# Re-timing the attention phase of a four-stage fused block: input load queue, when the next batch's normalisation is issued, and how the query projection leaves PSUM

A Trainium2 kernel in Tile, reviewed for correctness before it was run.

## The reference

~~~python
import numpy as np
import jax
import jax.numpy as jnp
def _softmax(x, axis=-1):
    return jax.nn.softmax(x, axis=axis)
def _gelu(x):
    return jax.nn.gelu(x, approximate=True)
def _silu(x):
    return jax.nn.silu(x)
def _sigmoid(x):
    return jax.nn.sigmoid(x)
def _layernorm(x, axis=-1, eps=1e-05):
    m = jnp.mean(x, axis=axis, keepdims=True)
    v = jnp.var(x, axis=axis, keepdims=True)
    return (x - m) / jnp.sqrt(v + eps)
def _scatter_add(tgt, idx, src, axis=0):
    return tgt.at[idx].add(src)
def _segment_sum(src, seg, n):
    return jax.ops.segment_sum(src, seg, n)
kernel_name = 'mk_flamingo_gated_d2_seqx_r4_57d6a2'
def setup_inputs(seed: int=0):
    np.random.seed(seed)
    _w = jnp.asarray
    def _rec_inputs():
        import jax
        import jax.numpy as jnp
        _rk = jax.random.key(seed)
        x = -0.000125 + 0.9999 * jax.random.normal(jax.random.fold_in(_rk, 1), (8, 512, 512), jnp.float32)
        _lenS = 512 - jax.random.randint(jax.random.fold_in(_rk, 7), (8,), 0, max(1, 512 // 4) + 1, jnp.int32)
        _lenS2 = 64 - jax.random.randint(jax.random.fold_in(_rk, 8), (8,), 0, max(1, 64 // 4) + 1, jnp.int32)
        _ctx_2048P = jax.random.normal(jax.random.fold_in(_rk, 11), (8, 16, 512), jnp.float32)
        _ctx_2048c = jax.random.dirichlet(jax.random.fold_in(_rk, 511), 0.3 * jnp.ones((16,), jnp.float32), (8, 64))
        _ctx_2048t = jnp.einsum('bsk,bkd->bsd', _ctx_2048c, _ctx_2048P)
        _ctx_2048t = _ctx_2048t * jax.lax.rsqrt(jnp.mean(jnp.square(_ctx_2048t)) + 1e-12) * 0.953939
        ctx_2048 = -1.52775e-05 + 0.999936 * (_ctx_2048t + 0.3 * jax.random.normal(jax.random.fold_in(_rk, 611), (8, 64, 512), jnp.float32))
        _validS = jnp.arange(512)[None, :] < _lenS[:, None]
        _validS2 = jnp.arange(64)[None, :] < _lenS2[:, None]
        _causal = jnp.tril(jnp.ones((512, 512), dtype=bool))
        mask_BxS2_bk0 = jnp.logical_not(jnp.broadcast_to(_validS2[:, :], (8, 64)))
        _g = jax.random.normal(jax.random.fold_in(_rk, 9001), (2, 2), jnp.float32)
        _g = jnp.sign(_g) * jnp.maximum(jnp.abs(_g), 1.0) + (_g == 0) * 1.0
        g_xattn = _g[0]
        g_ffn = _g[1]
        return (x, ctx_2048, mask_BxS2_bk0, g_xattn, g_ffn)
    x, ctx_2048, mask_BxS2_bk0, g_xattn, g_ffn = _rec_inputs()
    def _L0_xattn_setup():
        import jax, jax.numpy as jnp
        import numpy as np
        EPS = 1e-06
        NUM_HEADS = 16
        def _feature_map(x):
            return jnp.where(x > 0, x + 1.0, jnp.exp(x))
        key = jax.random.key(seed)
        ks = jax.random.split(key, 7)
        B, L, S, D = (4, 1024, 1024, 512)
        sc = 1.0 / np.sqrt(D)
        return {'query': jax.random.normal(ks[0], (B, L, D), jnp.float32), 'kv': jax.random.normal(ks[1], (B, S, D), jnp.float32), 'Wq': jax.random.normal(ks[2], (D, D), jnp.float32) * sc, 'Wg': jax.random.normal(ks[3], (D, D), jnp.float32) * sc, 'bg': jnp.ones((D,), jnp.float32), 'Wkv': jax.random.normal(ks[4], (2 * D, D), jnp.float32) * sc, 'Wo': jax.random.normal(ks[5], (D, D), jnp.float32) * sc}
    _L0_xattn_all = _L0_xattn_setup()
    _L0_xattn_in = {k: v for k, v in _L0_xattn_all.items() if k in ('Wq', 'Wg', 'bg', 'Wkv', 'Wo')}
    del _L0_xattn_all
    def _L0_ffn_setup():
        import jax, jax.numpy as jnp
        import numpy as np
        L, N, E, H, K = (512, 8, 512, 2048, 8)
        key = jax.random.key(seed)
        ks = jax.random.split(key, 6)
        return {'x': jax.random.normal(ks[0], (L, N, E), dtype=jnp.float32), 'proj1': jax.random.normal(ks[1], (H, E), dtype=jnp.float32) * 0.02, 'proj1_bias': jax.random.normal(ks[2], (H,), dtype=jnp.float32) * 0.02, 'proj2': jax.random.normal(ks[3], (E, H), dtype=jnp.float32) * 0.02, 'proj2_bias': jax.random.normal(ks[4], (E,), dtype=jnp.float32) * 0.02, 'gate_w': jax.random.normal(ks[5], (E, K), dtype=jnp.float32)}
    _L0_ffn_all = _L0_ffn_setup()
    _L0_ffn_in = {k: v for k, v in _L0_ffn_all.items() if k in ('proj1', 'proj1_bias', 'proj2', 'proj2_bias', 'gate_w')}
    del _L0_ffn_all
    def _L1_xattn_setup():
        import jax, jax.numpy as jnp
        import numpy as np
        key = jax.random.key(seed)
        k1, k2, k3 = jax.random.split(key, 3)
        B, S, D, M = (8, 512, 512, 128)
        hidden_states = jax.random.normal(k1, (B, S, D), dtype=jnp.float32)
        memory_tokens = jax.random.normal(k2, (B, M, D), dtype=jnp.float32)
        memory_mask = jax.random.randint(k3, (B, M), 0, 2).astype(jnp.bool_)
        return {'hidden_states': hidden_states, 'memory_tokens': memory_tokens, 'memory_mask': memory_mask}
    _L1_xattn_all = _L1_xattn_setup()
    _L1_xattn_in = {k: v for k, v in _L1_xattn_all.items() if k in ()}
    del _L1_xattn_all
    def _L1_ffn_setup():
        import jax, jax.numpy as jnp
        import numpy as np
        TOP_K = 8
        NUM_GROUPS = 8
        key = jax.random.key(seed)
        ks = jax.random.split(key, 6)
        T_B, T_S, H, I, E, G = (1, 512, 512, 192, 32, NUM_GROUPS)
        hidden_states = jax.random.normal(ks[0], (T_B, T_S, H), dtype=jnp.float32)
        gate_weight = jax.random.normal(ks[1], (E, H), dtype=jnp.float32) * 0.02
        gate_up_proj = jax.random.normal(ks[2], (E, 2 * I, H), dtype=jnp.float32) * 0.02
        down_proj = jax.random.normal(ks[3], (E, H, I), dtype=jnp.float32) * 0.02
        merge_groups = jax.random.randint(ks[4], (E,), 0, G, dtype=jnp.int64)
        merge_groups = merge_groups.at[:G].set(jnp.arange(G, dtype=jnp.int64))
        dominant_experts = jax.random.randint(ks[5], (G,), 0, E, dtype=jnp.int64)
        return {'hidden_states': hidden_states, 'gate_weight': gate_weight, 'gate_up_proj': gate_up_proj, 'down_proj': down_proj, 'merge_groups': merge_groups, 'dominant_experts': dominant_experts}
    _L1_ffn_all = _L1_ffn_setup()
    _L1_ffn_in = {k: v for k, v in _L1_ffn_all.items() if k in ('gate_weight', 'gate_up_proj', 'down_proj', 'merge_groups', 'dominant_experts')}
    del _L1_ffn_all
    return {'x': x, 'ctx_2048': ctx_2048, 'mask_BxS2_bk0': mask_BxS2_bk0, 'g_xattn': g_xattn, 'g_ffn': g_ffn, 'L0_xattn_Wq': _L0_xattn_in['Wq'], 'L0_xattn_Wg': _L0_xattn_in['Wg'], 'L0_xattn_bg': _L0_xattn_in['bg'], 'L0_xattn_Wkv': _L0_xattn_in['Wkv'], 'L0_xattn_Wo': _L0_xattn_in['Wo'], 'L0_ffn_proj1': _L0_ffn_in['proj1'], 'L0_ffn_proj1_bias': _L0_ffn_in['proj1_bias'], 'L0_ffn_proj2': _L0_ffn_in['proj2'], 'L0_ffn_proj2_bias': _L0_ffn_in['proj2_bias'], 'L0_ffn_gate_w': _L0_ffn_in['gate_w'], 'L1_ffn_gate_weight': _L1_ffn_in['gate_weight'], 'L1_ffn_gate_up_proj': _L1_ffn_in['gate_up_proj'], 'L1_ffn_down_proj': _L1_ffn_in['down_proj'], 'L1_ffn_merge_groups': _L1_ffn_in['merge_groups'], 'L1_ffn_dominant_experts': _L1_ffn_in['dominant_experts']}
def reference(x, ctx_2048, mask_BxS2_bk0, g_xattn, g_ffn, L0_xattn_Wq, L0_xattn_Wg, L0_xattn_bg, L0_xattn_Wkv, L0_xattn_Wo, L0_ffn_proj1, L0_ffn_proj1_bias, L0_ffn_proj2, L0_ffn_proj2_bias, L0_ffn_gate_w, L1_ffn_gate_weight, L1_ffn_gate_up_proj, L1_ffn_down_proj, L1_ffn_merge_groups, L1_ffn_dominant_experts):
    import jax
    import jax.numpy as jnp
    def _L0_xattn_ref(query, kv, Wq, Wg, bg, Wkv, Wo):
        import jax, jax.numpy as jnp
        import numpy as np
        EPS = 1e-06
        NUM_HEADS = 16
        def _feature_map(x):
            return jnp.where(x > 0, x + 1.0, jnp.exp(x))
        B, L, D = query.shape
        S = kv.shape[1]
        H = NUM_HEADS
        hd = D // H
        q = query @ Wq.T
        gate = jax.nn.sigmoid(query @ Wg.T + bg)
        kvp = kv @ Wkv.T
        k, v = jnp.split(kvp, 2, axis=-1)
        q = _feature_map(q.reshape(B, L, H, hd).transpose(0, 2, 1, 3))
        k = _feature_map(k.reshape(B, S, H, hd).transpose(0, 2, 1, 3))
        v = v.reshape(B, S, H, hd).transpose(0, 2, 1, 3)
        kv_summary = jnp.einsum('bhsd,bhse->bhde', k, v)
        k_sum = k.sum(axis=-2)
        z = 1.0 / (jnp.einsum('bhld,bhd->bhl', q, k_sum)[..., None] + EPS)
        attn = jnp.einsum('bhld,bhde->bhle', q, kv_summary) * z
        attn = attn.transpose(0, 2, 1, 3).reshape(B, L, D)
        out = attn * gate @ Wo.T
        return out
    def _L0_ffn_ref(x, proj1, proj1_bias, proj2, proj2_bias, gate_w):
        import jax, jax.numpy as jnp
        import numpy as np
        L, N, E, H, K = (512, 8, 512, 2048, 8)
        dst = jnp.argmax(jnp.einsum('lne,ek->lnk', x, gate_w), axis=-1)
        h = jax.nn.gelu(jnp.einsum('lne,he->lnh', x, proj1) + proj1_bias, approximate=False)
        out = jnp.einsum('lnh,eh->lne', h, proj2) + proj2_bias
        del dst
        return out
    def _L1_xattn_ref(hidden_states, memory_tokens, memory_mask):
        import jax, jax.numpy as jnp
        import numpy as np
        B, S, D = hidden_states.shape
        scale = 1.0 / jnp.sqrt(jnp.asarray(D, hidden_states.dtype))
        scores = jnp.einsum('bsd,bmd->bsm', hidden_states, memory_tokens) * scale
        neg_inf = jnp.asarray(-1e+30, scores.dtype)
        scores = jnp.where(memory_mask[:, None, :], scores, neg_inf)
        attn = jax.nn.softmax(scores, axis=-1)
        readout = jnp.einsum('bsm,bmd->bsd', attn, memory_tokens)
        valid_b = jnp.any(memory_mask, axis=-1)
        out = jnp.where(valid_b[:, None, None], readout, jnp.zeros_like(readout))
        return out
    def _L1_ffn_ref(hidden_states, gate_weight, gate_up_proj, down_proj, merge_groups, dominant_experts):
        import jax, jax.numpy as jnp
        import numpy as np
        TOP_K = 8
        NUM_GROUPS = 8
        B, S, H = hidden_states.shape
        G = dominant_experts.shape[0]
        x = hidden_states.reshape(-1, H)
        logits = jnp.einsum('th,eh->te', x, gate_weight)
        probs = jax.nn.softmax(logits.astype(jnp.float32), axis=-1).astype(logits.dtype)
        top_val, top_idx = jax.lax.top_k(probs, TOP_K)
        top_val = top_val / jnp.sum(top_val, axis=-1, keepdims=True)
        sel_group = merge_groups[top_idx]
        onehot = jax.nn.one_hot(sel_group, G, dtype=top_val.dtype)
        w_tg = jnp.einsum('tk,tkg->tg', top_val, onehot)
        gu = gate_up_proj[dominant_experts]
        dn = down_proj[dominant_experts]
        h = jnp.einsum('th,goh->tgo', x, gu)
        gate, up = jnp.split(h, 2, axis=-1)
        act = jax.nn.silu(gate) * up
        y = jnp.einsum('tgi,ghi->tgh', act, dn)
        out = jnp.einsum('tg,tgh->th', w_tg, y)
        return out.reshape(B, S, H)
    x = x + jnp.tanh(g_xattn[0]) * _L0_xattn_ref(_layernorm(x, axis=-1), ctx_2048, L0_xattn_Wq, L0_xattn_Wg, L0_xattn_bg, L0_xattn_Wkv, L0_xattn_Wo)
    x = x + jnp.tanh(g_ffn[0]) * _L0_ffn_ref(_layernorm(x, axis=-1), L0_ffn_proj1, L0_ffn_proj1_bias, L0_ffn_proj2, L0_ffn_proj2_bias, L0_ffn_gate_w)
    x = x + jnp.tanh(g_xattn[1]) * _L1_xattn_ref(_layernorm(x, axis=-1), ctx_2048, mask_BxS2_bk0)
    x = x + jnp.tanh(g_ffn[1]) * _L1_ffn_ref(_layernorm(x, axis=-1), L1_ffn_gate_weight, L1_ffn_gate_up_proj, L1_ffn_down_proj, L1_ffn_merge_groups, L1_ffn_dominant_experts)
    return x
_drawn_inputs = setup_inputs
def setup_inputs(seed=0):
    import zlib
    import numpy as np
    out = dict(_drawn_inputs(seed))
    spreads = {'g_ffn': (-1.0, 0.6), 'L0_xattn_bg': (1.0, 0.6)}
    factors = {'L0_xattn_Wq': 7.965,
     'L0_ffn_proj1_bias': 8.0,
     'L0_ffn_proj2_bias': 4.607,
     'L1_ffn_gate_weight': 8.0,
     'L1_ffn_gate_up_proj': 5.568,
     'L1_ffn_down_proj': 5.603}
    for name, (base, spread) in spreads.items():
        noise = np.random.default_rng([zlib.crc32(name.encode()), seed]).standard_normal(out[name].shape)
        drawn = base * np.exp(spread * noise) if base else spread * noise
        out[name] = jnp.asarray(drawn.astype(out[name].dtype))
    for name, factor in factors.items():
        out[name] = (out[name] * factor).astype(out[name].dtype)
    return out
~~~

## The kernel before

This version passed the check below.

Parts that the change does not touch are left out, as marked.

~~~python
import math
from contextlib import ExitStack
from types import SimpleNamespace
import concourse.bass as bass
import concourse.tile as tile
from concourse import mybir
from concourse._compat import with_exitstack
from concourse.bass import ds, ts
from concourse.masks import make_identity
F32 = mybir.dt.float32
I32 = mybir.dt.int32
U8 = mybir.dt.uint8
BF16 = mybir.dt.bfloat16
AF = mybir.ActivationFunctionType
ALU = mybir.AluOpType
AX = mybir.AxisListType
PSUM = bass.MemoryType.PSUM
P = 128
B, S, D = 8, 512, 512
M = 64
NT = S // P
NC = D // P
HD = 32
DFF = 2048
NF = DFF // P
E, G, I = 32, 8, 192
NJ = G * I // P
LN_EPS = 1e-5
ATT_EPS = 1e-6
NEG = 1e30
H2 = 256
class Ordered:
    def __init__(self, tc, name, on):
        self._tc, self._engine, self._name, self._on = tc, getattr(tc.nc, name), name, on
    def __getattr__(self, name):
        f = getattr(self._engine, name)
        if self._name not in self._on:
            return f
        def call(*args, **kw):
# ... lines 40 to 68 left out
):
    in_order = {"tensor", "vector", "scalar", "gpsimd", "sync"}
    nc = SimpleNamespace(**{e: Ordered(tc, e, in_order) for e in in_order})
    stack = ctx.enter_context
    const = stack(tc.tile_pool(name="const", bufs=1))
    work = stack(tc.tile_pool(name="work", bufs=2))
    small = stack(tc.tile_pool(name="small", bufs=2))
    dram = stack(tc.tile_pool(name="dram", bufs=1, space=bass.MemoryType.DRAM))
    phase = ExitStack()
    awork = phase.enter_context(tc.tile_pool(name="attention", bufs=1))
    first = ExitStack()
    start = first.enter_context(tc.tile_pool(name="start", bufs=1))
    ps = phase.enter_context(tc.tile_pool(name="ps", bufs=4, space=PSUM))
    kvp = first.enter_context(tc.tile_pool(name="kvp", bufs=2, space=PSUM))
    bank = {"ps": ps}
    def psum(name):
        return bank["ps"].tile([P, 512], F32, tag="ps", name=name)
    def acc_bank(name):
        return bank["acc"].tile([P, 2, H2], F32, tag="acc", name=name)
    def temp(name):
        return work.tile([P, 512], F32, tag="t2", name=name, bufs=8)
    def halves(t):
        return t.rearrange("p (n t) -> p n t", t=H2)
    RING = 16
    def ring(name):
        return work.tile([P, 2, H2], F32, tag="ring", name=name, bufs=RING)
    xs = {}
    between = {
        (ph, b): dram.tile([P, NT, D], F32, tag=f"x_{ph}_{b}", name=f"x_{ph}_{b}")
        for ph in ("ff0", "ff1")
        for b in range(B)
    }
    def load_x(ph, b):
        if ph == "xa0" and b % 4 == 3:
            t = awork.tile([P, NT, D], F32, tag="x4", name=f"x_{ph}{b}")
        else:
            t = work.tile([P, NT, D], F32, tag="x", name=f"x_{ph}{b}", bufs=3)
        if ph == "xa0":
            src = x[ts(b, S), :].rearrange("(t p) d -> p t d", p=P)
        else:
            src = between[ph, b]
        nc.sync.dma_start(out=t, in_=src)
        xs[ph, b] = t
    stores = []
    def flush():
        while stores:
            store_x(*stores.pop(0))
    def store_x(ph, b):
        t = xs.pop((ph, b))
        if ph == "ff1":
            for i in range(NT):
                nc.sync.dma_start(out=out[ds(b * S + i * P, P), :], in_=t[:, i, :])
        else:
            nc.scalar.dma_start(out=between[{"xa0": "ff0", "ff0": "ff1"}[ph], b], in_=t)
    ctx_pairs = [start.tile([P, D], F32, tag=f"ctx{n}", name=f"ctx2_{n}") for n in range(B // 2)]
    w_kv = {}
    def load_ctx(pair):
        nc.sync.dma_start(out=ctx_pairs[pair], in_=ctx_in[ts(pair, P), :])
    def load_kv(what, at):
        for c in range(NC):
            t = ring(f"w_{what}{c}").rearrange("p n f -> p (n f)")
            nc.sync.dma_start(out=t, in_=wkv[ts(c, P), at : at + D])
            w_kv[what, c] = t
    load_ctx(0)
    load_ctx(1)
    load_kv("k", 0)
    load_kv("v", D)
    load_x("xa0", 0)
    load_ctx(2)
    load_ctx(3)
    zeros = start.tile([P, P], F32, tag="zeros", name="zeros")
    nc.vector.memset(zeros, 0.0)
    idle = psum("idle")
    for _ in range(6):
        nc.tensor.matmul(idle[:, 0:P], lhsT=zeros, rhs=zeros, start=True, stop=True)
    ident = const.tile([P, P], F32, tag="ident", name="ident")
    make_identity(tc.nc, ident)
    heads = awork.tile([P, HD], F32, tag="heads", name="heads")
# ... lines 147 to 149 left out
    neg_half = const.tile([P, NT], F32, tag="neg_half", name="neg_half")
    nc.vector.memset(neg_half, -0.5)
    bg_sb = const.tile([P, NC], F32, tag="bg", name="bg_sb")
    for c in range(NC):
        nc.gpsimd.dma_start(out=bg_sb[ts(c, HD), :], in_=bg.rearrange("(h e) c -> c e h", e=HD)[c])
    gates_in = const.tile([P, 4], F32, tag="gates_in", name="gates_in")
    nc.gpsimd.dma_start(out=gates_in[:, 0:2], in_=g_xattn.partition_broadcast(P))
    nc.gpsimd.dma_start(out=gates_in[:, 2:4], in_=g_ffn.partition_broadcast(P))
    bg_half = const.tile([P, NC], F32, tag="bgh", name="bg_half")
    gates = const.tile([P, 4], F32, tag="gates", name="gates")
    gates_half = const.tile([P, 4], F32, tag="gates_half", name="gates_half")
    gate_xa0, gate_xa1, gate_ff0 = gates_half[:, 0:1], gates[:, 1:2], gates[:, 2:3]
    gate_ff1 = gates_half[:, 3:4]
    GATE = {"xa0": gate_xa0, "ff0": gate_ff0, "ff1": gate_ff1}
# ... lines 164 to 177 left out
    def combine(eng, w):
        for _ in combining(eng, w):
            pass
    def open_attention(name):
        t = awork.tile([P, 7, 2, H2], F32, tag=name, name=name)
        return [t[:, k] for k in range(7)]
    w_q, w_g, w_o = (open_attention(n) for n in ("w_q", "w_g", "w_o"))
    for half in range(2):
        for j in range(2):
            rows = wq.rearrange("(c p) f -> p c f", p=P)
            nc.sync.dma_start(out=w_q[2 * half + j], in_=rows[:, ts(half, 2), ts(j, H2)])
    raw_g = []
    for c in range(NC):
        raw_g.append(ring(f"raw_g{c}").rearrange("p n f -> p (n f)"))
        nc.sync.dma_start(out=raw_g[c], in_=wg[ts(c, P), :])
    rows = wo.rearrange("(c h e) f -> c h e f", c=NC, h=NC)
    for j in range(2):
        for h in range(NC):
            nc.sync.dma_start(out=w_o[2 * (h // 2) + j][:, h % 2, :], in_=rows[:, h, :, ts(j, H2)])
    load_x("xa0", 1)
    def order_gate():
        for c in range(NC):
            t = raw_g[c].rearrange("p (c h e) -> p h c e", c=NC, h=NC)
            for j in range(2):
                dst = w_g[2 * (c // 2) + j][:, c % 2, :].rearrange("p (h c e) -> p h c e", h=2, c=NC)
                nc.scalar.copy(dst, t[:, ts(j, 2)])
        combine(nc.gpsimd, w_g)
        combine(nc.gpsimd, w_o)
    store = {
        (ph, kind, i, q): dram.tile([P, 2, H2], F32, tag=f"{ph}_{kind}{i}_{q}", name=f"{ph}_{kind}{i}_{q}")
        for ph, kind, n in (("ff0", "up", 4), ("ff0", "down", 4), ("ff1", "up", 6), ("ff1", "down", 3))
        for i in range(n)
        for q in range(7)
    }
    picked = []
    def pick_experts():
        for g in range(G):
            picked.append(nc.sync.value_load(de_sb[0:1, g : g + 1], min_val=0, max_val=E - 1))
    def pieces(lo, hi, cut):
        at = lo
# ... lines 218 to 221 left out
    def raw_p1(t, i):
        src = p1.rearrange("(c p) f -> p c f", p=P)
        for half in range(2):
            for j in range(2):
                nc.sync.dma_start(
                    out=t[2 * half + j],
                    in_=src[:, ts(half, 2), DFF // 2 * j + H2 * i : DFF // 2 * j + H2 * (i + 1)],
                )
    def raw_p2(t, i):
        src = p2.rearrange("(c p) f -> p c f", p=P)
        for half in range(2):
            for j in range(2):
                c = NF // 2 * half + 2 * i
                nc.sync.dma_start(out=t[2 * half + j], in_=src[:, c : c + 2, ts(j, H2)])
    def raw_gu(t, i):
        for g, lo, hi in pieces(H2 * i, H2 * (i + 1), H2):
            for j in range(2):
                at = j * I + lo - g * I
                for half in range(2):
                    nc.sync.dma_start(
                        out=t[2 * half + j][:, :, lo - H2 * i : hi - H2 * i],
                        in_=gu[ds(picked[g], 1), ts(half, H2), at : at + hi - lo].rearrange(
# ... lines 244 to 246 left out
    def raw_dn(t, i):
        for g, lo, hi in pieces(512 * i, 512 * (i + 1), P):
            c = lo // P - 4 * i
            for j in range(2):
                nc.sync.dma_start(
                    out=t[2 * (c // 2) + j][lo % P : (hi - 1) % P + 1, c % 2, :],
                    in_=dn[ds(picked[g], 1), lo - g * I : hi - g * I, ts(j, H2)].rearrange(
# ... lines 254 to 256 left out
    def build_weights(ph, tile7):
        todo = {
            "ff0": (("up", raw_p1, 4), ("down", raw_p2, 4)),
            "ff1": (("up", raw_gu, 6), ("down", raw_dn, 3)),
        }[ph]
        todo = [(kind, raw, i) for kind, raw, n in todo for i in range(n)]
        def load(kind, raw, i):
            t = tile7(f"{ph}_{kind}{i}")
            raw(t, i)
            return t
        t = load(*todo[0])
        yield
        for n, (kind, raw, i) in enumerate(todo):
            following = load(*todo[n + 1]) if n + 1 < len(todo) else None
            yield from combining(nc.gpsimd, t)
            for q in range(7):
                nc.sync.dma_start(out=store[ph, kind, i, q], in_=t[q])
            yield
            t = following
    def normed(ph, b, tag):
        xb = xs[ph, b]
        xnT = work.tile([P, NC, S], F32, tag="xnT", name=f"xnT_{tag}")
        mv = small.tile([P, NT, 2], F32, tag="mv", name=f"mv_{tag}")
        if ph == "xa0":
            in_order.add("vector")
        for t in range(NT):
            st = small.tile([P, 6], F32, tag="st", name=f"st_{tag}_{t}")
            nc.vector.bn_stats(st, xb[:, t, :])
            nc.vector.bn_aggr(mv[:, t, :], st)
        if b:
            in_order.discard("vector")
        var = small.tile([P, NT], F32, tag="var", name=f"var_{tag}")
        nc.vector.tensor_scalar(var, mv[:, :, 1], LN_EPS, None, ALU.add)
        rstd = small.tile([P, NT], F32, tag="rstd", name=f"rstd_{tag}")
        nc.gpsimd.tensor_tensor(rstd, var, neg_half, ALU.pow)
        if ph == "xa0" or tag.startswith("ff1"):
            yield
        xn = {}
        def norm(t):
            xn[t] = work.tile([P, D], F32, tag="xn", name=f"xn_{tag}_{t}")
            nc.vector.tensor_scalar(
                xn[t], xb[:, t, :], mv[:, t, 0:1], rstd[:, t : t + 1], ALU.subtract, ALU.mult
            )
        def turn(t):
            pt = psum(f"pt_{tag}_{t}").rearrange("p (c q) -> p c q", q=P)
            for c in range(NC):
                nc.tensor.transpose(pt[:, c, :], xn[t][:, ts(c, P)], ident)
            nc.scalar.copy(xnT[:, :, ts(t, P)], pt)
        if ph == "xa0" and b == 0:
            norm(0)
            norm(1)
            yield
            for t in range(NT):
                turn(t)
                if t + 2 < NT:
                    norm(t + 2)
                yield
            return xnT
        for t in range(NT):
            norm(t)
            turn(t)
            yield
        return xnT
    turned = [dram.tile([P, NC, M], F32, tag=f"turned{b}", name=f"turned_{b}") for b in range(B)]
    shares = [dram.tile([G * NT, P], F32, tag=f"shares{b}", name=f"shares_{b}") for b in range(B)]
    blocks = {}
    kv = {}
    def keys_values():
        ctxT, k, v, banks = {}, {}, {}, {}
        for n in range(2):
            v[n] = start.tile([P, NC, P + HD], F32, tag=f"v{n}", name=f"v_{n}")
            nc.gpsimd.memset(v[n][:, :, P : P + HD], 1.0)
        def transposed(pair):
# ... lines 330 to 332 left out
            ctxT[pair] = start.tile([P, NC, P], F32, tag="ctxT", name=f"ctxT_{pair}", bufs=4)
            nc.scalar.copy(ctxT[pair], pt)
        def projected(what, pair):
            p = banks[what, pair] = psum(f"p{what}_{pair}")
# ... lines 337 to 340 left out
        def taken(what, pair):
            p = banks.pop((what, pair))
            if what == "k":
                k[pair] = start.tile([P, D], F32, tag="k", name=f"k_{pair}", bufs=2)
                features(k[pair], p, f"k_{pair}")
            else:
                nc.scalar.copy(v[pair % 2][:, :, 0:P], p.rearrange("p (c q) -> p c q", q=P))
        def summed(pair):
            p = [kvp.tile([P, NC, H2], F32, tag="kv", name=f"pkv_{2 * pair + r}") for r in range(2)]
# ... lines 350 to 360 left out
        def kept(pair):
            for r, p in enumerate(banks.pop(("s", pair))):
                b = 2 * pair + r
                summary = awork.tile([P, NC, HD], F32, tag=f"summary{b}", name=f"summary_{b}")
                copy = nc.vector.tensor_copy if r else nc.scalar.copy
                for h in range(NC):
                    copy(summary[ts(h, HD)], p[ts(h, HD), :, ts(h, HD)])
                ksum = awork.tile([P, NC, HD], F32, tag=f"ksum{b}", name=f"ksum_{b}")
                nc.vector.tensor_tensor(
                    ksum, p[:, :, P : P + HD], heads.unsqueeze(1).to_broadcast([P, NC, HD]), ALU.mult
                )
                kv[b] = summary, ksum
        def set_aside():
            for b in range(B):
                nc.sync.dma_start(out=turned[b], in_=ctxT[b // 2][:, :, ts(b % 2, M)])
        return transposed, projected, taken, summed, kept, set_aside
    def features(dst, src, tag):
        shape = [P, *src.shape[1:]]
        e = temp(f"fe_{tag}")
        if len(shape) == 3:
            e = halves(e)
        nc.scalar.activation(e, src, AF.Relu, scale=-1.0)
        nc.scalar.activation(e, e, AF.Exp, scale=-1.0)
        nc.vector.scalar_tensor_tensor(dst, src, 0.0, e, ALU.max, ALU.add)
    def prep_xa0(b):
        xnT = yield from normed("xa0", b, f"xa0_{b}")
        yield "last"
        blocks["xa0", b] = xnT, token_combinations("xa0", b, xnT)
    def token_combinations(ph, b, xnT):
        s = work.tile([P, 4, 2, H2], F32, tag="S", name=f"S_{ph}_{b}", bufs=1)
        a11, a12 = xnT[:, 0:2, 0:H2], xnT[:, 2:4, 0:H2]
        a21, a22 = xnT[:, 0:2, H2:S], xnT[:, 2:4, H2:S]
        nc.vector.tensor_tensor(s[:, 0], a21, a22, ALU.add)
        nc.vector.tensor_tensor(s[:, 1], s[:, 0], a11, ALU.subtract)
        nc.vector.tensor_tensor(s[:, 2], a11, a21, ALU.subtract)
        nc.vector.tensor_tensor(s[:, 3], a12, s[:, 1], ALU.subtract)
        return s
    def prep_ff0(b):
        if b == 0:
            yield
        xnT = yield from normed("ff0", b, f"ff0_{b}")
        xb = xs["ff0", b]
        for t in range(NT):
            nc.gpsimd.tensor_tensor(xb[:, t, :], xb[:, t, :], b2_sb, ALU.add)
        yield "last"
        blocks["ff0", b] = xnT, token_combinations("ff0", b, xnT)
    def cross_attention(b):
        xb = xs["ff1", b]
        c2 = hpool.tile([P, D], F32, tag="ctx", name=f"ctxd_{b}", bufs=2)
        for h in range(2):
            nc.gpsimd.dma_start(out=c2[ts(h, M), :], in_=ctx_in[ts(b, M), :])
        maskf = small.tile([P, M], F32, tag="maskf", name=f"maskf_{b}")
        in_order.add("vector")
        nc.vector.tensor_copy(maskf, mask_sb[:, ts(b, M)])
        in_order.clear()
        shift = small.tile([P, M], F32, tag="shift", name=f"shift_{b}")
        nc.vector.tensor_scalar(shift, maskf, 1.0, NEG, ALU.subtract, ALU.mult)
        gate = small.tile([P, 1], F32, tag="gate", name=f"gate_{b}")
        nc.vector.reduce_max(gate, maskf, AX.X)
        nc.vector.tensor_scalar(gate, gate, gate_xa1, None, ALU.mult)
        ctxT = hpool.tile([P, NC, M], F32, tag="ctxdT", name=f"ctxdT_{b}", bufs=2)
        nc.gpsimd.dma_start(out=ctxT, in_=turned[b])
        xnT = yield from normed("ff1", b, f"xa1_{b}")
        pst = psum(f"pst_{b}")[:, 0:H2]
        for c in range(NC):
            for r in range(2):
                nc.tensor.matmul(
                    pst[ts(r, M), :],
                    lhsT=ctxT[:, c, :],
                    rhs=xnT[:, c, :].rearrange("p (u r q) -> p r u q", u=2, r=2)[:, r],
                    start=c == 0,
                    stop=c == NC - 1,
                )
        scT = hpool.tile([P, H2], F32, tag="scT", name=f"scT_{b}", bufs=1)
        nc.scalar.copy(scT, pst)
        yield
        psc = psum(f"psc_{b}")[:, 0:H2]
# ... lines 438 to 440 left out
        sc = hpool.tile([P, NT, M], F32, tag="sc", name=f"sc_{b}", bufs=1)
# ... lines 442 to 445 left out
        top = small.tile([P, NT], F32, tag="top", name=f"top_{b}")
        nc.vector.tensor_reduce(top, sc, AX.X, ALU.max, negate=True)
        yield
        total = small.tile([P, NT], F32, tag="total", name=f"total_{b}")
# ... lines 450 to 453 left out
        coef = small.tile([P, NT], F32, tag="coef", name=f"coef_{b}")
# ... lines 455 to 462 left out
        eT = hpool.tile([P, NT // 2, P], F32, tag="eT", name=f"eT_{b}", bufs=1)
        nc.scalar.copy(eT, pe)
        yield
        for t in range(NT):
# ... lines 467 to 474 left out
    def prep_ff1(b):
        yield from cross_attention(b)
        xnT = yield from normed("ff1", b, f"ff1_{b}")
        plt = psum(f"plt_{b}")[:, 0:P]
        for c in range(NC):
# ... lines 480 to 487 left out
        lT = hpool.tile([P, P], F32, tag="lT", name=f"lT_{b}", bufs=1)
        nc.scalar.copy(lT, plt)
        yield
        pl = psum(f"pl_{b}")[:, 0 : NT * E]
        nc.tensor.transpose(pl, lT, ident)
        pl = pl.rearrange("p (t e) -> p t e", e=E)
        top = small.tile([P, NT], F32, tag="rtop", name=f"rtop_{b}")
        nc.vector.tensor_reduce(top, pl, AX.X, ALU.max, negate=True)
        pr = hpool.tile([P, NT, E], F32, tag="router", name=f"router_{b}", bufs=1)
# ... lines 497 to 499 left out
        best = small.tile([P, NT, 8], F32, tag="best", name=f"best_{b}")
        rest = hpool.tile([P, NT, E], F32, tag="rest", name=f"rest_{b}", bufs=1)
# ... lines 502 to 504 left out
        total = small.tile([P, NT], F32, tag="rtotal", name=f"rtotal_{b}")
# ... lines 506 to 509 left out
        wg_e = hpool.tile([P, G, E], F32, tag="wg_e", name=f"wg_e_{b}")
        w = small.tile([P, G, NT], F32, tag="w", name=f"w_{b}")
        for t in range(NT):
            if t:
                wg_e = hpool.tile([P, G, E], F32, tag="wg_e", name=f"wg_e_{b}_{t}")
# ... lines 515 to 517 left out
            nc.vector.tensor_reduce(w[:, :, t], wg_e, AX.X, ALU.add)
        for _ in range(4 if b == 0 else 2):
            yield
        pw = psum(f"pw_{b}")[0 : G * NT, 0:P]
        nc.tensor.transpose(pw, w.rearrange("p g t -> p (g t)"), ident)
        wT = hpool.tile([G * NT, P], F32, tag="wT", name=f"wT_{b}", bufs=1)
        nc.scalar.copy(wT, pw)
        nc.scalar.dma_start(out=shares[b], in_=wT)
        yield
        for i in range(2):
            spread_share(b, i)
        yield "last"
        blocks["ff1", b] = xnT, token_combinations("ff1", b, xnT)
    spread_of = {}
    def spread_share(b, i):
        t = hpool.tile([P, 2, S], F32, tag="share", name=f"share_{b}_{i}", bufs=3)
        rows = shares[b].rearrange("(g t) q -> g (t q)", t=NT)
        for n in range(2):
            for g, lo, hi in pieces(P * (2 * i + n), P * (2 * i + n + 1), P):
                nc.sync.dma_start(
                    out=t[lo % P : (hi - 1) % P + 1, n, :],
                    in_=rows[g : g + 1, :].partition_broadcast(hi - lo),
                )
        spread_of[b, i] = t
    ORDER = (1, 2, 6, 5, 7, 4, 3)
    SLOT = {1: 0, 2: 2, 3: 3, 4: 6, 5: 1, 6: 4, 7: 5}
    BANK = {1: "x", 6: "x", 7: "x", 4: "x", 5: "w", 3: "w", 2: "z"}
    OPENS = (1, 5, 2)
    class Unit:
# ... lines 547 to 555 left out
        def mark(self, m, k):
            return dict(start=m in OPENS and k == 0, stop=True, skip_group_check=True)
    class Up(Unit):
        kind = "up"
# ... lines 560 to 582 left out
        def after(self, m, p):
            if m in (1, 6, 7):
                self.s[m] = halves(temp(f"u{m}_{self.tag}"))
                nc.scalar.copy(self.s[m], p)
            if m == 2:
                self.first = self.part(1, 1, p, self.s[1])
                next(self.first)
            if m == 6:
                held = "scalar" in in_order
                in_order.add("scalar")
                for _ in self.first:
                    pass
                if not held:
                    in_order.discard("scalar")
            if m == 7:
# ... lines 598 to 602 left out
        def rest(self, part):
            for _ in part:
                pass
    inner = {}
    def combine_inner(at, prefix=""):
# ... lines 608 to 611 left out
    INNER = ("a11", "a12", "a21", "a22", "s1", "s2")
    def open_inner(ph, b, n):
        for k in INNER:
            inner[k] = hpool.tile([P, n, H2], F32, tag=k, name=f"{k}_{ph}_{b}")
    class Ff0Up(Up):
        def part(self, r, c, p, s):
            if (r, c) == (1, 1) and self.i == 0:
                open_inner("ff0", self.b, NF // 2)
            h = inner[f"a{r}{c}"][:, ts(self.i, 2), :]
            if s is not None:
                nc.vector.tensor_tensor(h, p, s, ALU.add)
                p = h
# ... lines 624 to 629 left out
    class Ff1Up(Up):
        def part(self, r, c, p, s):
            if (r, c) == (1, 1):
                if self.i == 0:
                    open_inner("ff1", self.b, NJ // 2)
                self.g = {}
            if c == 1:
                g = halves(temp(f"g{r}_{self.tag}"))
                th = halves(temp(f"th{r}_{self.tag}"))
                if s is not None:
                    nc.vector.tensor_tensor(g, p, s, ALU.add)
                    p = g
# ... lines 642 to 647 left out
                if r == 2:
                    h = inner["a2" + "12"[self.i % 2]][:, ts(self.i // 2, 2), :]
                    nc.vector.tensor_tensor(h, self.up22, g, ALU.mult)
            else:
                h = inner[f"a{r}" + "12"[self.i % 2]][:, ts(self.i // 2, 2), :]
                u = halves(temp(f"up{r}_{self.tag}"))
                nc.vector.tensor_tensor(u, p, s, ALU.add)
                if r == 2:
                    self.up22 = u
                else:
                    nc.vector.tensor_tensor(h, u, self.g[1], ALU.mult)
                    if self.i % 2:
                        combine_inner(ts(self.i // 2, 2))
    class Down(Unit):
# ... lines 662 to 668 left out
            a = self.inner[names[m]]
            w = self.weights(m)
            for k in range(self.chunks):
                for t in range(2):
                    nc.tensor.matmul(
                        p[:, t, :],
                        lhsT=a[:, k, ts(t, P)],
                        rhs=w[k // 2][:, k % 2, :],
                        **self.mark(m, 2 * k + t),
                    )
        def after(self, m, p):
            xb = xs[self.ph, self.b]
            parts = {1: (1, 1), 2: (1, 1), 6: (1, 2), 7: (2, 2), 4: (2, 1), 3: (1, 2)}
            todo = [(parts[m], p)] if m in parts else []
            if m == 7:
                todo.append(((2, 2), self.banks["w"]))
            for (r, c), src in todo:
                dst = xb[:, ts(r - 1, 2), ts(c - 1, H2)]
                nc.vector.scalar_tensor_tensor(dst, src, GATE[self.ph], dst, ALU.mult, ALU.add)
            if m == 6:
                s2, a12 = self.inner["s2"], self.inner["a12"]
                nc.vector.tensor_tensor(s2, a12, s2, ALU.subtract)
            if m == 3:
                stores.append((self.ph, self.b))
    class QUp(Up):
        ph, i = "xa0", 0
        def __init__(self, b):
            super().__init__("xa0", b, 0)
            self.tag = f"q{b}"
            self.q = aunits.tile([P, NC, S], F32, tag="q", name=f"q_{b}", bufs=2)
        def weights(self, m):
            return (w_q[SLOT[m]],)
        def part(self, r, c, p, s):
            if s is not None:
                t = halves(temp(f"qs{r}{c}_{self.tag}"))
                nc.vector.tensor_tensor(t, p, s, ALU.add)
                p = t
            yield
            features(self.q[:, ts(c - 1, 2), ts(r - 1, H2)], p, f"{r}{c}_{self.tag}")
    class GUp(Up):
        def __init__(self, b):
            super().__init__("xa0", b, 1)
            self.tag = f"g{b}"
            self.th = aunits.tile([P, NC, S], F32, tag="th", name=f"th_{b}")
        def weights(self, m):
            return (w_g[SLOT[m]],)
        def part(self, r, c, p, s):
            dst = self.th[:, ts(c - 1, 2), ts(r - 1, H2)]
            if s is not None:
                nc.vector.tensor_tensor(dst, p, s, ALU.add)
                p = dst
            yield
            for n in range(2):
                f = 2 * (c - 1) + n
                nc.scalar.activation(dst[:, n, :], p[:, n, :], AF.Tanh, bias=bg_half[:, f : f + 1], scale=0.5)
    over = {}
    def denominators(b, q):
        pd = psum(f"pd_{b}")
        for c in range(NC):
            nc.tensor.matmul(pd[ts(c, HD), :], lhsT=kv[b][1][:, c, :], rhs=q[:, c, :], start=True, stop=True)
            in_order.add("tensor")
        in_order.discard("tensor")
        z = temp(f"z_{b}")
        nc.vector.tensor_scalar(z, pd, ATT_EPS, None, ALU.add)
        yield
        for r in range(2):
            nc.vector.reciprocal(z[:, ts(r, H2)], z[:, ts(r, H2)])
            yield
        over[b] = dram.tile([P, S], F32, tag=f"over{b}", name=f"over_{b}")
        nc.sync.dma_start(out=over[b], in_=z)
        yield
    def spread(b):
        rows = over[b].rearrange("(c h k) t -> c k h t", c=NC, k=8)
        over[b] = aunits.tile([P, NC, S], F32, tag="over", name=f"spread_{b}")
        for c in range(NC):
            nc.sync.dma_start(out=over[b][ts(c, HD)], in_=rows[c, 0].partition_broadcast(HD))
    def gated(b, th, half):
        for h in (2 * half, 2 * half + 1):
# ... lines 747 to 760 left out
    def attended(b, th, pn):
        if b < B - 1:
            a = aunits.tile([P, 2, 2, 2, H2], F32, tag="a", name=f"a_{b}")
        else:
            a = work.tile([P, NC, S], F32, tag="xnT", name=f"a_{b}").rearrange(
                "p (r c) (n t) -> p r c n t", c=2, n=2
            )
        for h in range(NC):
            nc.vector.tensor_tensor(
                a[:, :, h // 2, h % 2, :], halves(th[:, h, :]), halves(pn[h]), ALU.mult
            )
        for k in ("s1", "s2"):
            inner["x" + k] = aunits.tile([P, 2, H2], F32, tag=k, name=f"{k}_xa0_{b}")
# ... lines 774 to 777 left out
    class ODown(Down):
        def __init__(self, b):
            super().__init__("xa0", b, 2)
            self.prefix = "x"
        def weights(self, m):
# ... lines 783 to 792 left out
    work_list = (
        [("xa0", b, prep_xa0(b)) for b in range(B)]
        + [("ff0", b, prep_ff0(b)) for b in range(B)]
        + [("ff1", b, prep_ff1(b)) for b in range(B)]
    )
    ready = set()
    def some(prep):
        if prep not in ready and next(prep, None) == "last":
            ready.add(prep)
    transposed, projected, taken, summed, kept, set_aside = keys_values()
    b1_sb = const.tile([P, NF], F32, tag="b1", name="b1_sb")
    nc.gpsimd.dma_start(out=b1_sb, in_=b1)
    b2_sb = const.tile([P, D], F32, tag="b2", name="b2_sb")
    nc.gpsimd.dma_start(out=b2_sb, in_=b2.partition_broadcast(P))
    mask_sb = const.tile([P, B * M], U8, tag="mask", name="mask_sb")
    nc.gpsimd.dma_start(out=mask_sb, in_=mask.partition_broadcast(P))
    de_sb = const.tile([1, G], I32, tag="de", name="de_sb")
    nc.gpsimd.dma_start(out=de_sb, in_=de)
    prep = work_list[0][2]
    transposed(0)
    transposed(1)
# ... lines 814 to 821 left out
    taken("v", 1)
    next(prep)
    transposed(2)
    transposed(3)
    summed(0)
    projected("k", 2)
    next(prep)
    kept(0)
    next(prep)
    next(prep)
    taken("k", 2)
    summed(1)
# ... lines 834 to 840 left out
    summed(2)
    projected("v", 3)
    kept(2)
    taken("v", 3)
    next(prep)
    summed(3)
    kept(3)
    for _ in prep:
        pass
    set_aside()
    first.close()
    bank["acc"] = phase.enter_context(tc.tile_pool(name="acc", bufs=4, space=PSUM, reuse_waits="tile"))
    aunits = phase.enter_context(tc.tile_pool(name="attention_units", bufs=1, reuse_waits="tile"))
    in_order -= {"tensor", "vector", "scalar"}
    builder = build_weights("ff0", lambda name: [ring(f"raw_{name}_{q}") for q in range(7)])
    done = None
    ticks = iter(range(10**6))
    def tick():
        if next(ticks) % 3 == 2:
            next(builder, None)
    for b in range(B):
        prep = work_list[b + 1][2]
        if b == B // 2 + 1:
            nc.vector.tensor_scalar(b2_sb, b2_sb, gate_ff0, None, ALU.mult)
        q = QUp(b)
        for n, (u, m) in enumerate(steps([q])):
            u.step(m)
            if done and n in (1, 3):
                gated(done[0], done[2], n // 2)
            if b == B - 1 and n == 1:
                load_x("ff0", 0)
            if n == 4:
                flush()
                some(prep)
            tick()
        if done:
            attended(done[0], done[2], numerators(*done[0:2]))
        g = GUp(b)
        den = denominators(b, q.q)
        for n, (u, m) in enumerate(steps([g])):
            u.step(m)
            in_order.discard("tensor")
            tick()
            if n == 1:
                if b + 2 < B:
                    load_x("xa0", b + 2)
                elif b + 1 == B:
                    load_x("ff0", 1)
            if b == B - 1 and n > 2:
                next(den, None)
            if n == 5:
                some(prep)
        if not done:
            for _ in den:
                pass
            spread(b)
        if b == B - 1:
            spread(b)
            pn = numerators(b, q.q)
        for n, (u, m) in enumerate(steps([ODown(done[0])] if done else [])):
            u.step(m)
            in_order.discard("tensor")
            if b < B - 1:
                next(den, None)
                if n == 6:
                    spread(b)
            elif n in (1, 2):
                gated(b, g.th, n - 1)
            elif n == 4:
                attended(b, g.th, pn)
            if n in (0, 2, 4):
                some(prep)
            tick()
        for _ in prep:
            pass
        done = b, q.q, g.th
    for _ in builder:
        pass
    def units_of(ph, b):
        if ph == "ff0":
            return [Ff0Up(ph, b, i) for i in range(4)] + [Down(ph, b, NF // 2)]
        return [Ff1Up(ph, b, i) for i in range(6)] + [Down(ph, b, NJ // 2)]
    later = []
    plan = []
    for n in range(B, 3 * B):
        plan += [(u, m, n) for u, m in steps(units_of(*work_list[n][0:2]), later)]
    plan += [(u, m, 3 * B - 1) for u, m in later]
    ring_w = {}
    def load_steps():
        for u, m, _ in plan:
            key = (u.ph, u.kind, u.b, u.i, m)
            ring_w[key] = []
            for i in [u.i] if u.kind == "up" else range(u.chunks // 2):
                t = ring(f"w_{u.ph}_{u.kind}_{u.b}_{i}_{m}")
                nc.sync.dma_start(out=t, in_=store[u.ph, u.kind, i, SLOT[m]])
                ring_w[key].append(t)
                yield
    loads = load_steps()
    for _ in range(RING):
        next(loads)
    for u, m in [*steps([ODown(B - 1)]), *late]:
        u.step(m)
    late.clear()
    flush()
    phase.close()
    bank.update(
        ps=stack(tc.tile_pool(name="ff_ps", bufs=3, space=PSUM, reuse_waits="tile")),
        acc=stack(tc.tile_pool(name="ff_acc", bufs=5, space=PSUM, reuse_waits="tile")),
    )
    hpool = stack(tc.tile_pool(name="inner", bufs=1, reuse_waits="tile"))
    router_sb = hpool.tile([P, NC, E], F32, tag="router_w", name="router_sb")
    nc.gpsimd.dma_start(out=router_sb, in_=router.rearrange("(c p) e -> p c e", p=P))
    of_group = hpool.tile([P, G, E], F32, tag="of_group", name="of_group")
    mg_i = hpool.tile([P, E], I32, tag="mg_i", name="mg_i")
    nc.gpsimd.dma_start(out=mg_i, in_=mg.rearrange("e o -> o e").partition_broadcast(P))
    mg_f = hpool.tile([P, E], F32, tag="mg_f", name="mg_f")
    def groups():
        nc.vector.tensor_copy(mg_f, mg_i)
        for g in range(G):
            nc.vector.tensor_scalar(of_group[:, g, :], mg_f, float(g), None, ALU.is_equal)
    in_order &= {"sync"}
    build = ExitStack()
    buildp = build.enter_context(tc.tile_pool(name="build", bufs=2, reuse_waits="tile"))
    def build_tiles(name):
        t = buildp.tile([P, 7, 2, H2], F32, tag="build", name=f"build_{name}")
        return [t[:, q] for q in range(7)]
    pick_experts()
    builder = build_weights("ff1", build_tiles)
    def steps_of(ph, b, _):
        return 5 if ph == "ff0" else 21 if b else 23
    at, held = None, False
    for u, m, n in plan:
        if n != at:
            if n > B:
                in_order.clear()
            if at is not None and n < 3 * B:
                for _ in work_list[n][2]:
                    pass
            at, k, held = n, 0, False
        u.step(m)
        for _ in range(1 if u.kind == "up" else u.chunks // 2):
            next(loads, None)
        k += 1
        if k == 6:
            flush()
        if u.kind == "up" and u.ph == "ff1" and m == 5 and u.i < 4:
            spread_share(u.b, u.i + 2)
        if k % 4 == 0:
            next(builder, None)
        if n + 1 == 3 * B:
            continue
        if n == B + 2 and k == 10:
            groups()
        if k == 20 and n + 2 < 3 * B:
            load_x(*work_list[n + 2][0:2])
        prep = work_list[n + 1][2]
        if held:
            if u.kind == "down" and u.b == work_list[n][1] and m == 2:
                for _ in prep:
                    pass
            continue
        until = sum(p == n for _, _, p in plan) - 6
        count = steps_of(*work_list[n + 1])
        if k * count // until > (k - 1) * count // until:
            held = next(prep, None) == "last"
    flush()
    build.close()
def kernel(**inputs):
# ... lines 1009 to 1035 left out
    for name, v in laid_out.items():
        v = np.ascontiguousarray(v)
        arrays[f"in_{name}"] = v
        args.append(
            nc.dram_tensor(f"in_{name}", v.shape, U8 if v.dtype == bool else mybir.dt.from_np(v.dtype), kind="ExternalInput").ap()
        )
    args.append(nc.dram_tensor("out", (B * S, D), F32, kind="ExternalOutput").ap())
# ... lines 1043 to 1047 left out
~~~

## The change

The change smooths the pipeline of the first cross-attention phase. Later input loads move from the sync queue to the scalar queue, so they no longer sit in the strictly ordered sync stream among weight loads and stores. The query projection copies its one PSUM-direct quadrant into an SBUF temporary, so the accumulator bank is released sooner. The next batch's layer norm and transposes start later and are spread over the gate and output steps; in the last trip the transposes run after the attention product has released its PSUM banks.

~~~diff
--- before.py
+++ after.py
@@ -106,9 +106,10 @@
         if ph == "xa0":
             src = x[ts(b, S), :].rearrange("(t p) d -> p t d", p=P)
         else:
             src = between[ph, b]
-        nc.sync.dma_start(out=t, in_=src)
+        queue = nc.scalar if ph == "xa0" and b > 1 else nc.sync
+        queue.dma_start(out=t, in_=src)
         xs[ph, b] = t
     stores = []
     def flush():
         while stores:
@@ -288,9 +289,9 @@
         var = small.tile([P, NT], F32, tag="var", name=f"var_{tag}")
         nc.vector.tensor_scalar(var, mv[:, :, 1], LN_EPS, None, ALU.add)
         rstd = small.tile([P, NT], F32, tag="rstd", name=f"rstd_{tag}")
         nc.gpsimd.tensor_tensor(rstd, var, neg_half, ALU.pow)
-        if ph == "xa0" or tag.startswith("ff1"):
+        if ph == "xa0" or tag.startswith("ff1") or tag == "ff0_0":
             yield
         xn = {}
         def norm(t):
             xn[t] = work.tile([P, D], F32, tag="xn", name=f"xn_{tag}_{t}")
@@ -395,10 +396,8 @@
         nc.vector.tensor_tensor(s[:, 2], a11, a21, ALU.subtract)
         nc.vector.tensor_tensor(s[:, 3], a12, s[:, 1], ALU.subtract)
         return s
     def prep_ff0(b):
-        if b == 0:
-            yield
         xnT = yield from normed("ff0", b, f"ff0_{b}")
         xb = xs["ff0", b]
         for t in range(NT):
             nc.gpsimd.tensor_tensor(xb[:, t, :], xb[:, t, :], b2_sb, ALU.add)
@@ -698,12 +697,14 @@
             self.q = aunits.tile([P, NC, S], F32, tag="q", name=f"q_{b}", bufs=2)
         def weights(self, m):
             return (w_q[SLOT[m]],)
         def part(self, r, c, p, s):
+            t = halves(temp(f"qs{r}{c}_{self.tag}"))
             if s is not None:
-                t = halves(temp(f"qs{r}{c}_{self.tag}"))
                 nc.vector.tensor_tensor(t, p, s, ALU.add)
-                p = t
+            else:
+                nc.scalar.copy(t, p)
+            p = t
             yield
             features(self.q[:, ts(c - 1, 2), ts(r - 1, H2)], p, f"{r}{c}_{self.tag}")
     class GUp(Up):
         def __init__(self, b):
@@ -870,9 +871,8 @@
             if b == B - 1 and n == 1:
                 load_x("ff0", 0)
             if n == 4:
                 flush()
-                some(prep)
             tick()
         if done:
             attended(done[0], done[2], numerators(*done[0:2]))
         g = GUp(b)
@@ -885,17 +885,19 @@
                 if b + 2 < B:
                     load_x("xa0", b + 2)
                 elif b + 1 == B:
                     load_x("ff0", 1)
-            if b == B - 1 and n > 2:
+            if b == B - 1 and n > 3:
                 next(den, None)
-            if n == 5:
+            if n == 3 or n > 3 and not done:
                 some(prep)
         if not done:
             for _ in den:
                 pass
             spread(b)
         if b == B - 1:
+            for _ in den:
+                pass
             spread(b)
             pn = numerators(b, q.q)
         for n, (u, m) in enumerate(steps([ODown(done[0])] if done else [])):
             u.step(m)
@@ -907,9 +909,9 @@
             elif n in (1, 2):
                 gated(b, g.th, n - 1)
             elif n == 4:
                 attended(b, g.th, pn)
-            if n in (0, 2, 4):
+            if n in ((0, 1, 3, 5) if b < B - 1 else (4, 5, 6)):
                 some(prep)
             tick()
         for _ in prep:
             pass
~~~

## The check

The check is the build for the chip, then a run in the instruction-level simulator with its race detector on. The run must end, and the outputs must be finite and agree with the reference within bounds. The ways it can end:

A. it passes
B. a data race: two accesses to the same memory (SBUF, PSUM or DRAM) that nothing orders, a PSUM bank conflict among them
C. a semaphore race: a wait that different increments can meet, or an increment or clear that is not ordered with a wait and can change what the wait sees
D. deadlock or hang: instructions wait on each other for ever, whether the build finds the cycle, the simulator stops, or the run times out
E. NaN or inf turns up in an output or on the way
F. wrong values: finite, but they differ from the reference by more than the check allows
G. a read of memory that was never written or still holds another tile's data, or an access out of bounds
H. the build refuses the kernel: no space, an operand or instruction that the hardware rules do not allow, or a check of the builder such as low-precision accumulation
I. the chip stops the program with an error

## The review, before the run

Ordering risks come first. After `in_order -= {"tensor", "vector", "scalar"}` only gpsimd and sync stay ordered for the whole loop. A slot deadlock therefore needs a tile whose release waits on something forced behind it.

**`load_x` on the scalar queue.** Tag `x` has three slots, and batches 3 and 7 use `x4`.
- Trip 0 loads batch 2 while 0 and 1 are live, which makes three.
- In trip b, `flush()` at Q step 4 stores batch b-2. The load of b+2 follows at G step 1.
- Batch 4 therefore takes the slot of 0, 5 that of 1, and 6 that of 2. Batch 7 takes `x4` after batch 3 is stored in trip 5.
- `load_x("ff0", 0)` finds batch 4's slot free, and `load_x("ff0", 1)` follows the store of batch 5.
- Tile tracks the DMA write against the earlier store and the later readers, whichever queue issues it. Scalar is not ordered at that call, so no manual edge is added. Safe.

**`QUp.part`.** Only the (2,1) quadrant arrives without `s`, assuming the elided lines follow the Winograd schedule.
- `nc.scalar.copy(t, p)` writes a full `[P, 2, H2]` fp32 view from an accumulator view of the same shape. `features` already handles that three-dimensional shape.
- Tag `t2` has eight slots. Live together are about `u6`, one `t`, one `e`, and in the last trip `z`, so there is ample room.
- Values do not change, and every byte read was written.

**Generator counts.** `prep_xa0` yields after the statistics, after each of four turns, and then "last".
- Trip 0 advances it at G steps 3 to 6.
- Trips 1 to 6 advance it at G step 3 and output steps 0, 1, 3 and 5.
- `for _ in prep` always drains the rest, so `blocks` is set before the next trip.
- `prep_ff0(0)` loses its opening yield and gains one after `rstd`. `tag == "ff0_0"` matches only that call. `xs["ff0", 0]` exists from Q step 1 of trip 7, before the statistics at G step 3.

**Denominators in trip 7.** The generator needs four advances before `over[b]` is sent. Steps 4, 5 and 6 give three, and the new `for _ in den: pass` before `spread(b)` gives the fourth. q is complete by then.

**Tag `xnT`, two slots: the place that deserves the least trust.** The first-write order is reversed in trip 7.
- Previously `xnT_ff0_0` was first written in the G steps, before `a_7`. Now `attended` at output step 4 writes `a_7` first, and `turn(0)` follows.
- `a_7` takes the slot of `xnT_xa0_6`, free since batch 6's gate unit finished.
- `xnT_ff0_0` takes the slot of `xnT_xa0_7`, whose last reader is batch 7's gate unit. Even a step deferred into the output loop precedes step 4.
- `a_7` needs `pn`, `th` and the spread tile, and none of these depends on `xnT_ff0_0`. There is no cycle.
- `xnT_ff0_1` comes after `ODown(B - 1)` has read `a_7`.

**PSUM tag `ps`, four banks.** `pn` appears to hold four banks from `numerators` until `attended` in trip 7. The transposes now begin after `attended` in code order, which is easier than the old steps 0 and 2. In other trips `attended` follows `numerators` at once, leaving `pd` and the `pt` tiles room.

**Single-slot `S`, `s1`, `s2`.** Where a deferred step reads the old tile, the new writer sits on an unordered engine, as before. The moved work adds no edge back to those readers.

**gpsimd order.** The `pow` moves among the builder's combines, but its inputs come from earlier loads. Nothing waits forward.

**Space and numerics.** No tile tag or pool grows. The arithmetic is the same fp32, and two-input vector operands still start on partition 0.

The remaining doubt is in the elided lines: `steps`, `numerators` and `Ordered`.

A 0.90, B 0.01, C 0.01, D 0.05, E 0.005, F 0.01, G 0.005, H 0.01, I 0.00

Forecast: A

## The result

The version passed the check. It also gave the right result on a Trainium2 chip.

## An earlier try

An earlier version of this change deadlocked:

~~~text
DeadlockException: Deadlock detected!
Tile xn_ff0_0_2_2749 (needed by I-2750, InstTensorScalarPtr from kernel.py::298) is waiting for a slot of tag 'xn' of pool 'work' (bufs=2); all of that tag's slots are held by xn_ff0_0_0_2710, xn_ff0_0_1_2726.
Tile pt_ff0_0_0_2712 (needed by I-2713, InstMatmult from kernel.py::304) is waiting for a slot of tag 'ps' of pool 'ps' (bufs=4); all of that tag's slots are held by pn0_7_2684, pn1_7_2685, pn2_7_2686, pn3_7_2687.
Tile w_ff0_up_0_2_6_2985 (needed by I-2986, InstDMACopy from kernel.py::40) is waiting for a slot of tag 'ring' of pool 'work' (bufs=16); all of that tag's slots are held by w_ff0_up_0_0_1_2801, w_ff0_up_0_0_2_2803, w_ff0_up_0_0_3_2815, w_ff0_up_0_0_4_2813, w_ff0_up_0_0_5_2807, w_ff0_up_0_0_6_2805, w_ff0_up_0_0_7_2809, w_ff0_up_0_1_1_2811, w_ff0_up_0_1_2_2817, w_ff0_up_0_1_3_2829, w_ff0_up_0_1_4_2827, w_ff0_up_0_1_5_2821, w_ff0_up_0_1_6_2819, w_ff0_up_0_1_7_2823, w_ff0_up_0_2_1_2825, w_ff0_up_0_2_2_2831.
If the tiles on a line above must be live at the same time, raise bufs= for their tag or give some of them another tag.
  line 1045, in kernel: with tile.TileContext(nc) as tc:
~~~

From that version to this one:

~~~diff
--- before.py
+++ after.py
@@ -904,19 +904,19 @@
             in_order.discard("tensor")
             if b < B - 1:
                 next(den, None)
                 if n == 6:
                     spread(b)
             elif n in (1, 2):
                 gated(b, g.th, n - 1)
             elif n == 4:
                 attended(b, g.th, pn)
-            if n in (0, 1, 3, 5):
+            if n in ((0, 1, 3, 5) if b < B - 1 else (4, 5, 6)):
                 some(prep)
             tick()
         for _ in prep:
             pass
         done = b, q.q, g.th
     for _ in builder:
         pass
     def units_of(ph, b):
         if ph == "ff0":
~~~

## Which parts matter

Each of these was run through the same check:

- the change without its part at lines 110 to 110 (from `nc.sync.dma_start(out=t, in_=src)`) of the kernel before: passed the check
- the change without its part at lines 292 to 292 (from `if ph == "xa0" or tag.startswith("ff1"):`) of the kernel before: passed the check
- the change without its part at lines 399 to 705 (from `if b == 0:`) of the kernel before: passed the check

## Why

The decisive place is trip 7, where the next phase's first transposes meet the last attention product. The one-line difference from the earlier try decides it.

**Code order in the earlier try.**
- `pn = numerators(b, q.q)` comes first. Its tiles `pn0_7_2684` to `pn3_7_2687` take all four `ps` banks.
- The G loop's single call has already spent the `ff0_0` yield. `some(prep)` at output step 0 therefore runs `norm(0)` and `turn(0)`. That needs `pt_ff0_0_0_2712` and makes the first write of `xnT_ff0_0`.
- `attended` comes later, at step 4. It is the last reader of the `pn` tiles, and it writes `a_7`.

**The cycle.**
- The waiter `pt_ff0_0_0_2712` stands after the holders `pn0_7` to `pn3_7`, and before the reads that would release them.
- That alone need not deadlock, because vector is unordered here and `attended` could run ahead.
- It cannot, because of `a = work.tile([P, NC, S], F32, tag="xnT", name=f"a_{b}")`. For the last batch, `a_7` shares tag `xnT` with `xnT_ff0_0`, and tiles of one tag are first written in code order.
- So `a_7` waits behind `xnT_ff0_0`, which waits for the transposes into `pt_ff0_0_0`, which wait for the `pn` banks, which wait for the multiply into `a_7`.

The tool text names the `ps` half. The `xnT` half is inferred from the printed lines. The `xn` and `ring` lines are consequences: the norms fill two slots that no transpose empties, and the sync queue loads weights that no unit can use.

**Why this version holds.** `(4, 5, 6)` places `turn(0)` after `attended`, which stands earlier in the same step 4. `a_7` is now first in tag order and takes the slot of `xnT_xa0_6`. The multiplies then free the `pn` banks and the transposes follow.

**Why the version before held.** Its G step 5 ran `turn(0)` before `numerators`, so `xnT_ff0_0` already had its slot. Later turns could wait for banks without blocking `a_7`. Two of the runs with a part left out fit this:
- Without the `ff0_0` yield, `turn(0)` falls at G step 3, before `numerators`, and the check passes.
- With the old opening yield kept, the first turn falls at output step 5, after `attended`, and the check passes.

The versions with the first turn on either side of the pair passed; the try with it between the two deadlocked.

**Denominators.** The generator reaches `over[b]` only on its fourth advance. With G steps 0 to 6, `n > 3` gives three advances, and `for _ in den: pass` before `spread(b)` supplies the rest. Without that drain, `spread(7)` would look up a key that does not exist (not run).

**Load queue.** Batches 2 to 7 load through `nc.scalar`. The slot's earlier store and the later readers are tracked as accesses to the tile, whichever queue issues the load. The run without this part passed too, so neither queue is needed for correctness.

**Query copy.** `nc.scalar.copy(t, p)` writes the whole fp32 temporary before `features` reads it, and tag `t2` has eight slots. The run without this part and the opening-yield part passed.

**Not settled.** No run leaves out the moved `some(prep)` calls or the `den` change one at a time. The old steps `(0, 2, 4)` with the rest of the change kept should deadlock in the same way (not run). Nothing shown says whether the kernel became faster.

## On a chip

The stated result closes the main question: this version also gave the right result on a Trainium2 chip. The Trainium skill's PSUM page says that two engines on one bank and quadrant at once raise an error on the chip, so a chip run also exercises the order around the reused `ps` banks, which the check's race detector covers under ending B; how many chip runs were made is not shown.

## The review in hindsight

The forecast was right, and the step that decided it was the trip 7 trace: "Now `attended` at output step 4 writes `a_7` first, and `turn(0)` follows." It rested on two facts read from the code. `attended` stands before `some(prep)` inside step 4, and the last batch's `a` uses tag `xnT`. The review also picked tag `xnT` as the place deserving the least trust, and the earlier try deadlocked in that neighbourhood.

One real gap remains. The review closed `xnT` and the four `ps` banks as separate items, and said of the transposes in trip 7 that they begin after `attended` in code order, which is "easier than the old steps 0 and 2", but not what would go wrong otherwise. The hazard lies in the two joined: a first turn placed after `numerators` and before `attended` makes each tag wait on the other. At the old steps 0 and 2 the first turn had already run in the G loop, which the review noted under `xnT` but did not join to the banks. Joining them would have shown why the split `if b < B - 1 else (4, 5, 6)` matters.

## What to carry to other kernels

When work is moved along a schedule, list the tags its first writes touch and check whether another consumer uses the same tags in the opposite order. A tile that waits for a full tag need not deadlock by itself; one way it does is when the release of that tag needs a first write that queues, in a second tag, behind a tile written from the waiter. Look first at the special-cased trip, where a buffer is borrowed from another tag. When the number of generator advances changes, count the yields and drain before the result is used.
